# A change to a kernel

A Trainium2 kernel in raw Bass. Each change is traced through the code before it is run; then its result is given, and at the end why.

## The inputs

From the reference program:

~~~python
kernel_name = 'mk_lm_tower_d1_tok_ids1024_r4_4e2a29'
~~~

The reference program's inputs, by name, type and shape:

~~~text
x: int32 [4, 512]
L0_tok_weight: float32 [256, 50257]
L0_tok_bias: float32 [256]
L0_attn_x_r: float32 [1, 1, 256]
L0_attn_x_w: float32 [1, 1, 256]
L0_attn_x_k: float32 [1, 1, 256]
L0_attn_x_v: float32 [1, 1, 256]
L0_attn_x_a: float32 [1, 1, 256]
L0_attn_x_g: float32 [1, 1, 256]
L0_attn_w0: float32 [1, 1, 256]
L0_attn_w1: float32 [256, 64]
L0_attn_w2: float32 [64, 256]
L0_attn_a0: float32 [1, 1, 256]
L0_attn_a1: float32 [256, 64]
L0_attn_a2: float32 [64, 256]
L0_attn_v0: float32 [1, 1, 256]
L0_attn_v1: float32 [256, 32]
L0_attn_v2: float32 [32, 256]
L0_attn_g1: float32 [256, 128]
L0_attn_g2: float32 [128, 256]
L0_attn_k_k: float32 [1, 1, 256]
L0_attn_k_a: float32 [1, 1, 256]
L0_attn_r_k: float32 [4, 64]
L0_attn_Wr: float32 [256, 256]
L0_attn_Wk: float32 [256, 256]
L0_attn_Wv: float32 [256, 256]
L0_attn_Wo: float32 [256, 256]
L0_attn_ln_w: float32 [256]
L0_attn_ln_b: float32 [256]
L0_ffn_w_red: float32 [256, 16]
L0_ffn_wg: float32 [8, 16]
L0_ffn_W1: float32 [8, 256, 512]
L0_ffn_b1: float32 [8, 512]
L0_ffn_W2: float32 [8, 512, 256]
L0_ffn_b2: float32 [8, 256]
~~~

## The kernel

This version passes the check below. Parts that the changes do not touch are left out, as marked.

~~~python
import functools
from contextlib import ExitStack
import concourse.bass as bass
from concourse import mybir
F32 = mybir.dt.float32
U32 = mybir.dt.uint32
ALU = mybir.AluOpType
ACT = mybir.ActivationFunctionType
AX = mybir.AxisListType
B, T, C = 4, 512, 256
H, HS = 4, 64
L = 32
TILES = T // L
CH = 2
SLABS = TILES // CH
BLK = CH * B
NT = BLK * L
# ... lines 18 to 20 left out
E, HID, G = 8, 512, 16
HC = HID // 128
# ... lines 23 to 29 stand in the diff
LN_EPS, GN_EPS, KEY_LEAST = 1e-5, 0.00064, 1e-24
ORDER = """E.norm:3 E.turn:3 E.fold:3 E.mean:3
Q.X0:0 F.xn:2 P.norm:1 O.red:-1 Q.T0:0 P.v:1 Q.X1:0 P.lv:1 Q.T1:0 P.lwa:1 F.xT:2 O.yn:-1 N.st:-2
# ... lines 33 to 46 stand in the diff
    steps = [(step[:step.index(":")], int(step[step.index(":") + 1:])) for step in ORDER]
    least, most = min(ahead for _, ahead in steps), max(ahead for _, ahead in steps)
    for turn in range(-most, SLABS - 1):
        for step, ahead in steps:
            if 0 <= turn + ahead < SLABS:
                yield step, turn + ahead
    for step in LAST:
        yield step[:step.index(":")], int(step[step.index(":") + 1:])
def build(nc, table, tokens, tok_bias, consts, W, w1, w2, a1, a2, v1, v2, g1, g2, w_red, wg, W1, W2, b2, kept, out):
    ctx = ExitStack()
    with ctx:
        def sem(name):
            return ctx.enter_context(nc.semaphore(name))
        at = [0]
        WORDS = 52000
        arena = ctx.enter_context(nc.sbuf_tensor("arena", [128, WORDS], F32))
        def carve(*dims):
            n = 1
            for d in dims:
                n *= d
            flat = arena[:, at[0]:at[0] + n]
            at[0] += n
            assert at[0] <= WORDS, at[0]
            if len(dims) == 1:
                return flat
            names = "abcdef"[:len(dims)]
            return flat.rearrange(f"p ({' '.join(names)}) -> p {' '.join(names)}",
                                  **{k: d for k, d in zip(names[:-1], dims[:-1])})
        res = xn2 = carve(TILES, C)
        cst = {}
# ... lines 77 to 83 left out
        ln_w, ln_b = cst["ln_rows"][:, 0:C], cst["ln_rows"][:, C:2 * C]
# ... lines 85 to 88 left out
        stdev2, rstd2, less_mean2 = carve(TILES), carve(TILES), carve(TILES)
        eps_ln, eps_gn, lift = carve(1), carve(1), carve(1)
# ... lines 91 to 100 stand in the diff
        xT = carve(2, CH + 1, B * L)
        xx = carve(2, NT).rearrange("p a (b t) -> p a b t", b=BLK)
        mix = [carve(2, NT) for _ in range(3)]
# ... lines 104 to 117 left out
        ysq, yn, z = carve(CH, C), carve(CH, C), carve(CH, C)
        yvar, yrs = carve(UN), carve(UN)
        zT = carve(2, NT)
        attn_end = at[0]
        woT = carve(2, 2, 128)
        from_x, std1, low_x = carve(TILES, E), carve(TILES), carve(NT)
        W2_sb = carve(E * HC * C)
        b2_sb = carve(E * C)
# ... lines 126 to 144 stand in the diff
        x_sT = [carve(2, 128) for _ in range(2)]
        h_pre = [carve(HC, 128) for _ in range(2)]
        hT = [carve(HC, 128) for _ in range(2)]
        o_b, o_s = ([carve(C) for _ in range(2)] for _ in range(2))
        ps = ctx.enter_context(nc.psum_tensor("ps", [128, 8, 512], F32))
        names = """wg_sum wg_inv fold_ps fold_ok route_ps top_ok route consts_in bias_in wk_in wr_in weights_in ids_in rows_in0 rows_in1 rows_in zeroed m_half w_half s_half biased res_ok stats1_ok
        mom1_ok sd1_ok rstd1_ok lessm_ok xn_ok xT_ps xT_carry xT_ok xx_ok mix_ok k_ps kk_ok sq_ok r_ps v_ps v_ok lv_ps lv_ok
        vd_ok lwa_ps la_ok vga_ps a_ok t1_ok vg_ok vs_ok v2_ok wup_ps sig_ok lg_ps g_ps g_ok cum_ps invp_ok nrm_ps nmax_ok
        lnk_ok key_ok rk_ok ar_ok rt_ps rt_ok kP_ok bP_ok tokk_ps tokk_ok tokb_ps tokb_ok vsum_ok vmean_ok vc_ok rtv_ok
# ... lines 154 to 160 stand in the diff
        block = ctx.enter_context(nc.Block())
        def after(engine, name, n, most=None):
            if n > 0:
                engine.wait_ge(s[name], n if most is None else min(n, most))
        def quarter(b):
            return slice(L * b, L * b + L)
        def half(e):
# ... lines 168 to 174 left out
        def flat(x):
            return x.rearrange("p a b -> p (a b)")
# ... lines 177 to 179 left out
        def _(sp):
# ... lines 181 to 186 left out
            sp.dma_start(w_sb["v"], W[2]).then_inc(s["weights_in"], 16)
            for dst, src in ((v1_sb, v1), (w1_sb, w1), (a1_sb, a1), (g1_sb, g1)):
                sp.dma_start(dst, src[:, :, :]).then_inc(s["weights_in"], 16)
            for dst, src, rows in ((w2_sb, w2, 65), (a2_sb, a2, 128), (v2_sb, v2, 33), (g2_sb, g2, 128)):
                sp.dma_start(dst[0:rows, :], src[:, :]).then_inc(s["weights_in"], 16)
            sp.dma_start(wo_sb[:, :, 0:C], W[3]).then_inc(s["weights_in"], 16)
            sp.wait_ge(s["zero_ok"], 1)
            sp.dma_start(kept[0:1, :].rearrange("r (w x) -> r w x", w=2), zero_row[0:1, :].unsqueeze(1).broadcast_to([1, 2, C])).then_inc(s["trash_in"], 16)
            def keep(i):
                of = kept[1 + i * CH * 128:1 + (i + 1) * CH * 128, :].rearrange("(c p) (w x) -> p c w x", p=128, w=2)
# ... lines 197 to 203 stand in the diff
            sp.dma_start(b2_sb, b2[:, :]).then_inc(s["b2_in"], 16)
            for i in range(SLABS):
                keep(i)
            def load_w(q):
                if q >= WB:
                    sp.wait_ge(s["pre_ok"], q - WB + 1)
                e = sp.value_load(owner[0:1, q:q + 1], min_val=0, max_val=E - 1)
                sp.dma_start(W1_s[q % WB], W1[bass.ds(e, 1)].rearrange("e p x -> (e p) x")).then_inc(s[f"w1_in{q % WB}"], 16)
            sp.wait_ge(s["owner_u"], 1)
# ... lines 213 to 217 left out
        def _(pool):
# ... lines 219 to 227 left out
            def emit(step, i):
                n, par = i + 1, i % 2
                if step == "F.stats":
                    pool.wait_ge(s["biased"], n)
                    rows = res[:, i * CH:(i + 1) * CH, :]
                    P.tensor_tensor(rows, rows, bias_rows.unsqueeze(1).broadcast_to([128, CH, C]), ALU.add).then_inc(s["res_ok"], 1)
                elif step == "P.lv":
                    pool.wait_ge(s["v_ok"], n)
                    P.tensor_tensor(v2nd, v, v, ALU.subtract).then_inc(s["vd_ok"], 1)
                elif step == "P.vga":
                    pool.wait_ge(s["vg_ok"], n)
                    pool.wait_ge(s["vd_ok"], n)
                    P.tensor_tensor(v2nd, v2nd, vgate, ALU.mult).then_inc(s["vs_ok"], 1)
                    pool.wait_ge(s["vs_ok"], n)
                    P.tensor_tensor(v2nd, v2nd, v, ALU.add).then_inc(s["v2_ok"], 1)
                elif step == "P.g":
                    P.tensor_tensor(gw[par], gate, ln_w.unsqueeze(1).broadcast_to([128, CH, C]), ALU.mult)
                elif step == "P.vc":
                    pool.wait_ge(s["vmean_ok"], n)
                    P.tensor_tensor(per_unit(vc[par]), per_unit(v2nd), vmean.unsqueeze(2).broadcast_to([128, UN, HS]), ALU.subtract).then_inc(s["vc_ok"], 1)
                elif step == "P.q":
                    pool.wait_ge(s["rt_ok"], n)
                    P.tensor_tensor(per_unit(rtv), per_unit(v2nd), rt.unsqueeze(2).broadcast_to([128, UN, HS]), ALU.mult).then_inc(s["rtv_ok"], 1)
                    pool.wait_ge(s["rtv_ok"], n)
                    P.tensor_tensor(rtv, rtv, ln_b.unsqueeze(1).broadcast_to([128, CH, C]), ALU.add).then_inc(s["rtvb_ok"], 1)
                    pool.wait_ge(s["rtvb_ok"], n)
                    pool.wait_ge(s["g_ok"], n)
                    last = P.tensor_tensor(qg[par], rtv, gate, ALU.mult)
                    if i == SLABS - 1:
                        last.then_inc(s["qg_ok"], 1)
                elif step == "O.yn" and i < SLABS - 1:
                    pool.wait_ge(s["yn_ok"], n)
# ... lines 260 to 265 stand in the diff
                pool.indirect_dma_start(out=x_s[q % XB].rearrange("p w x -> p (w x)"), out_offset=None, in_=kept[:, :],
                                        in_offset=bass.IndirectOffsetOnAxis(ap=rows_u[:, q:q + 1], axis=0)
                                        ).then_inc(s[f"xs_in{q % XB}"], 16)
            pool.wait_ge(s["trash_in"], 16)
            pool.wait_ge(s["xn2_kept"], 16 * SLABS)
# ... lines 271 to 277 stand in the diff
                    fetch(q + XB)
                pool.indirect_dma_start(out=out[:, :], out_offset=bass.IndirectOffsetOnAxis(ap=out_u[:, q:q + 1], axis=0),
                                        in_=o_s[q % 2], in_offset=None).then_inc(s[f"o_out{q % 2}"], 16)
        @block.scalar
        def _(act):
            A = nc.scalar
# ... lines 284 to 289 stand in the diff
                    act.wait_ge(s["mom1_ok"], n)
                    A.activation(stdev[:, 0:CH], moments[:, 0:CH, 1], ACT.Ln, bias=eps_ln).then_inc(s["sd1_ok"], 1)
                    act.wait_ge(s["sd1_ok"], n)
                    A.activation(std1[:, i * CH:(i + 1) * CH], stdev[:, 0:CH], ACT.Exp, scale=0.5)
                    A.activation(rstd[:, 0:CH], stdev[:, 0:CH], ACT.Exp, scale=-0.5).then_inc(s["rstd1_ok"], 1)
# ... lines 295 to 390 left out
                elif step == "O.red":
                    act.wait_ge(s["yvar_ok"], n)
                    A.activation(yrs, yvar, ACT.Ln, scale=1.0 / HS, bias=eps_gn).then_inc(s["lny_ok"], 1)
                    act.wait_ge(s["lny_ok"], n)
                    A.activation(yrs, yrs, ACT.Exp, scale=-0.5).then_inc(s["yrs_ok"], 1)
                elif step == "N.rs":
                    rows = slice(i * CH, (i + 1) * CH)
                    act.wait_ge(s["mom2_ok"], n)
                    A.activation(stdev2[:, rows], moments2[:, rows, 1], ACT.Ln, bias=eps_ln).then_inc(s["sd2_ok"], 1)
                    act.wait_ge(s["sd2_ok"], n)
# ... lines 401 to 410 stand in the diff
                    act.wait_ge(s["wg_inv"], 1)
                    A.activation(wgs[0:E, 2:3], wgs[0:E, 1:2], ACT.Exp, scale=-0.5).then_inc(s["wg_inv"], 1)
                elif step == "E.turn" and i == 0:
                    act.wait_ge(s["fold_ps"], 1)
                    A.copy(wgT[0:G, :], ps[0:G, 4, 0:E]).then_inc(s["fold_ok"], 1)
                elif step == "E.fold" and i == 0:
                    act.wait_ge(s["fold_ps"], 2)
                    A.copy(flat(wl), ps[:, 4, 2 * E:4 * E]).then_inc(s["fold_ok"], 1)
                elif step == "E.out" and i == 0:
                    act.wait_ge(s["fold_ps"], 4)
                    A.copy(woT.rearrange("p a b x -> p (a b x)"), ps[:, 4, :]).then_inc(s["fold_ok"], 1)
                    act.wait_ge(s["fold_ps"], 5)
                    A.copy(wo_sb[:, :, C:C + E], ps[:, 6, 0:2 * E].rearrange("p (a e) -> p a e", a=2)).then_inc(s["fold_ok"], 1)
                elif step == "O.zT":
                    act.wait_ge(s["zT_ps"], n)
# ... lines 426 to 433 stand in the diff
                act.wait_ge(s["xsT_ps"], q + 1)
                if q >= 2:
                    act.wait_ge(s["h_ps"], q - 1)
                nc.scalar.copy(x_sT[b], ps[:, b, 0:256].rearrange("p (a t) -> p a t", a=2)).then_inc(s["xsT_ok"], 1)
            def gelu_h(q):
# ... lines 439 to 446 stand in the diff
                if q + 1 < SORTED:
                    gelu_h(q + 1)
        @block.vector
        def _(dve):
            V = nc.vector
            V.memset(zero_row, 0.0).then_inc(s["zero_ok"], 1)
# ... lines 453 to 459 stand in the diff
            V.memset(less_least, -KEY_LEAST)
# ... lines 461 to 470 left out
            V.tensor_scalar(less_k_a, head_of["k_a"], -1.0, 1.0, ALU.mult, ALU.add).then_inc(s["zeroed"], 1)
# ... lines 472 to 477 stand in the diff
                                                  scalar=mixed_by[MIXES[j]][:, p:p + 1],
# ... lines 479 to 481 left out
            def emit(step, i):
                n, par = i + 1, i % 2
                t_m, u_m = tu[par][:, 0], tu[par][:, 1]
                if step == "F.stats":
                    dve.wait_ge(*((s["rows_in"], 16 * (TILES - 2 * CH)) if i > 1 else (s[f"rows_in{i}"], 16 * CH)))
                    V.tensor_tensor(xn, res[:, i * CH:(i + 1) * CH, :], bias_rows.unsqueeze(1).broadcast_to([128, CH, C]), ALU.add).then_inc(s["biased"], 1)
# ... lines 488 to 590 left out
                    V.tensor_tensor(state_by, ps_state, state_by, ALU.add).then_inc(s["s_ok0"], 1)
# ... lines 592 to 600 left out
                elif step == "O.yn":
                    dve.wait_ge(s["yrs_ok"], n)
                    V.scalar_tensor_tensor(out=per_unit(yn), in0=ps[:, 5, :].rearrange("p (u x) -> p u x", u=UN), scalar=1.0,
                                           in1=yrs.unsqueeze(2).broadcast_to([128, UN, HS]), op0=ALU.mult, op1=ALU.mult).then_inc(s["yn_ok"], 1)
                    if i == SLABS - 1:
                        dve.wait_ge(s["yn_ok"], n)
                        dve.wait_ge(s["qg_ok"], 1)
                        V.tensor_tensor(yn, yn, gw[par], ALU.mult).then_inc(s["yg_ok"], 1)
                        dve.wait_ge(s["yg_ok"], n)
# ... lines 610 to 623 stand in the diff
                    dve.wait_ge(s["slab_ok"], n)
# ... lines 625 to 631 left out
                elif step == "N.lm":
                    rows = slice(i * CH, (i + 1) * CH)
# ... lines 634 to 636 left out
                elif step == "R.M":
                    j, first, past = CHOICES[i]
                    rows = slice(first, past)
# ... lines 640 to 648 left out
                    V.tensor_copy(topf[:, rows], topi[:, rows, 0]).then_inc(s["top_ok"], 1)
# ... lines 650 to 655 stand in the diff
                    dve.wait_ge(s["wg_sum"], 1)
                    V.reduce_sum(wgs[0:E, 0:1], wgsq[0:E, :], axis=AX.X).then_inc(s["wg_sum"], 1)
# ... lines 658 to 662 left out
                elif step == "E.mean" and i == 0:
                    dve.wait_ge(s["fold_ps"], 3)
                    V.scalar_tensor_tensor(out=wl, in0=ps[:, 5, 0:E].unsqueeze(1).broadcast_to([128, 2, E]), scalar=-1.0 / C, in1=wl,
# ... lines 666 to 731 stand in the diff
                V.tensor_tensor(h_pre[b], ps[:, 2 + b, :].rearrange("p (m t) -> p m t", m=HC),
                                W1_s[q % WB][:, 2 * HID:2 * HID + HC].unsqueeze(2).broadcast_to([128, HC, 128]), ALU.add).then_inc(s["pre_ok"], 1)
            def result(q):
# ... lines 735 to 737 left out
                V.tensor_tensor(o_b[b], ps[:, 6 + b, 0:C], b2_sb[:, bass.ds(e * C, C)], ALU.add).then_inc(s["ob_ok"], 1)
                dve.wait_ge(s["ob_ok"], q + 1)
                if q >= 2:
                    dve.wait_ge(s[f"o_out{b}"], 16 * (q // 2))
# ... lines 742 to 748 stand in the diff
# ... lines 749 to 751 left out
        def _(pe):
            pe.wait_ge(s["consts_in"], 16)
            pe.wait_ge(s["zeroed"], 1)
# ... lines 755 to 760 stand in the diff
                        last = mul(pair(ps[:, bank, :], h2), w[:, kt, h2 * 128:(h2 + 1) * 128], src[:, kt, :], start=kt == 0, stop=kt == 1)
# ... lines 762 to 776 left out
            def emit(step, i):
# ... lines 778 to 1097 left out
                elif step == "E.out" and i == 0:
# ... lines 1099 to 1105 left out
                    for kt in range(2):
# ... lines 1107 to 1135 stand in the diff
                pe.wait_ge(s[f"xs_in{q % XB}"], 16 * (q // XB + 1))
# ... lines 1137 to 1171 left out
def kernel(**inputs):
# ... lines 1173 to 1176 left out
    P = "L0_attn_"
    def two(w):
        return np.ascontiguousarray(w.reshape(2, 128, -1).transpose(1, 0, 2))
    row = np.arange(128)
# ... lines 1181 to 1189 left out
    made = {
# ... lines 1191 to 1197 left out
        "tile_rows": np.broadcast_to(128 * np.arange(TILES, dtype=f), (128, TILES)),
        "tile_no": np.broadcast_to(np.arange(SORTED, dtype=f), (128, SORTED)),
        "slots": np.broadcast_to(np.arange(128, dtype=f), (128, 128)),
        "spare_no": (1 + TILES * 128 + row[:, None] + 128 * np.arange(SORTED)[None, :]).astype(f),
        "row_no": (1 + row[:, None] + 128 * np.arange(TILES)[None, :]).astype(f),
        "iota": np.broadcast_to(np.arange(E, dtype=f), (128, E)),
# ... lines 1204 to 1209 stand in the diff
        "table": np.ascontiguousarray(a["L0_tok_weight"].T),
        "tokens": np.ascontiguousarray(a["x"].reshape(B, TILES, L).transpose(0, 2, 1).reshape(128, TILES)).view(np.uint32),
# ... lines 1212 to 1232 left out
~~~

## The check

Each version is built for the chip and then run in the instruction-level simulator with its race detector on. The run must end, and the outputs must be finite and agree with the reference within bounds. A version can fail by a data race, a semaphore race, a deadlock, NaN or inf, wrong values, a read of memory that it has not written, or a refusal by the build. The simulator fills memory that was never written with NaN and refuses most reads of bytes that still belong to an earlier tile. The race detector takes semaphore waits and drains, with what follows from them, as order. Queue order serves between TensorE's matmuls and transposes, except in the row-tile case below; on another engine it does not order a compute instruction's write after an earlier compute instruction's read, whatever the distance. It also counts as data races, when nothing orders them, two engines on one PSUM bank and 32-partition quadrant, reads included; two matmuls from different row tiles of one tiling mode into one bank and quadrant; and two Pool instructions in which different Q7 cores both read or both write the same 16 partitions, the cores being counted from each operand's start partition. A wait on an engine's compute instruction covers its earlier compute instructions. Most reads of SBUF or PSUM bytes last written under another tensor's name are refused, padding included.

## Change 1, to the kernel above

~~~diff
--- before.py
+++ after.py
@@ -23,7 +23,7 @@
 FT = 4
 FN = FT * 128
 WB, XB = 4, 8
-ROUTE = """scan_t more start tiles end base passed start2 place place2 place3 place_int slot_int slot base_no of_tile owner owner2 esum score spare""".split()
+ROUTE = """scan start place place2 rank rank_int slot_int slot blk ej esum_0 score_0 tot_b place_b more place2_b tiles rank_b end rank_int_b base slot_int_b both slot_b both2 blk_b sel_1 ej_b sel_2 passed owner owner2 esum score spare""".split()
 SORTED = TILES + E - 1
 DECAY = -0.6065306597126334
 LIFT, LN2 = 20, 0.6931471805599453
@@ -33,14 +33,17 @@
 Q.X2:0 P.vga:1 F.xx:2 Q.T2:0 P.key:1 P.wup:1 Q.W0:0 O.zT:-1 P.lg:1 E.out:1 N.rs:-2 Q.X3:0 P.cum:1 P.vc:1 N.lm:-2 P.decay:1 N.xn:-2
 Q.T3:0 P.rt:1 Q.A0:0 P.kP:1 P.ar:1 P.tokk:1 P.bP:1 Q.S0:0 P.k:2 P.M:1 F.stats:3 F.rstd:3 P.q:1 O.out:-1
 Q.W1:0 P.g:1 O.add:-1 Q.A1:0 P.tokb:1 P.masks:1 Q.S1:0 O.sq:0 P.r:2 """.split()
-LAST = """Q.X0:7 O.red:6 O.yn:6 Q.T0:7 N.st:5 Q.X1:7 N.rs:5 N.lm:5 Q.T1:7 O.zT:6 N.xn:5 Q.X2:7 Q.T2:7 Q.W0:7 O.out:6 O.add:6 Q.X3:7 N.st:6 Q.T3:7 N.rs:6 N.lm:6
-Q.A0:7 R.M:5 Q.S0:7 Q.W1:7 R.M:6 Q.A1:7 Q.S1:7 O.sq:7 N.xn:6 O.red:7 O.yn:7 O.zT:7 O.out:7 R.M:7 O.add:7 N.st:7 N.rs:7 N.lm:7 N.xn:7""".split()
+LAST = """Q.X0:7 U.1a:7 O.red:6 O.yn:6 Q.T0:7 U.2b:7 N.st:5 Q.X1:7 O.zT:6 N.rs:5 N.lm:5 R.M:5 Q.T1:7 N.xn:5 O.half:6 Q.X2:7 O.out:6 Q.T2:7 O.add:6 Q.W0:7 R.M:6 N.st:6
+Q.X3:7 R.P:7 N.rs:6 N.lm:6 Q.T3:7 U.1f:7 Q.A0:7 R.A:7 R.E:7 U.1g:7 Q.S0:7 U.1h:7 R.F:7 R.G0:7 Q.W1:7 R.G1:7 R.S0:7 Q.A1:7 R.G2:7 R.S1:7 Q.S1:7 O.sq:7 O.red:7 R.G3:7 R.S2:7
+R.S3:7 O.yn:7 N.xn:6 O.zT:7 O.out:7 R.M:7 O.add:7 N.st:7 N.rs:7""".split()
+GROUPS = [(0, 4), (4, 8), (8, 12), (12, 14), (14, 16)]
+EARLIER = 14
 CHOICES = {5: (0, 0, 12), 6: (1, 12, 14), 7: (2, 14, 16)}
 MIXES = ["x_k", "x_r", "x_v", "x_w", "x_a", "x_g"]
 HEADED = ["k_k", "k_a", "a0"]
 CONSTS = [("ident", 128), ("ones_bd", 128), ("tri", B * SL), ("within", 2 * L), ("pairs", L), ("eye", L), ("low", 4 * L), ("iota", E),
           ("before", 128), ("tile_rows", TILES), ("tile_no", SORTED), ("slots", 128), ("row_no", TILES), ("spare_no", SORTED), ("mixes", 2 * len(MIXES)), ("headed", 2 * len(HEADED)), ("r_k_of", H),
-          ("ln_rows", 2 * C)]
+          ("ln_rows", 2 * C), ("expert_of", E), ("tile_less", SORTED)]
 def routed(step):
     return ROUTE.index(step) + 1
 def turns():
@@ -91,10 +94,10 @@
         ids = carve(TILES).bitcast(U32)
         zero_row = carve(C)
         ident = cst["ident"]
+        wo_sb = carve(2, C + E)
         shared = at[0]
         bias_rows = carve(C)
         w_sb = {k: carve(2, C) for k in "rkv"}
-        wo_sb = carve(2, C + E)
         w1_sb, a1_sb, v1_sb, g1_sb = carve(2, 64), carve(2, 64), carve(2, 32), carve(2, 128)
         w2_sb, a2_sb, v2_sb, g2_sb = carve(C), carve(C), carve(C), carve(C)
         xn = carve(CH, C)
@@ -126,19 +129,22 @@
         wred_sb, wl = carve(2 * 128), carve(2, E)
         wg_sb, wgn, wgsq, wgT, wgs = carve(G), carve(G), carve(G), carve(E), carve(3)
         logits, ex, onehot = carve(TILES, E), carve(TILES, E), carve(TILES, E)
-        ones_sb, keep_e = carve(128), carve(E * TILES)
+        ones_sb, keep_e = carve(128), carve(E * EARLIER)
         top, topf = carve(TILES, E), carve(TILES)
         topi = carve(TILES, E).bitcast(U32)
         at[0] = shared
         esum, score = carve(TILES), carve(TILES)
-        upto_t, start_t = carve(E, TILES), carve(E, TILES)
-        more, tiles_e, end_e, base_e = carve(E, TILES), carve(E), carve(E), carve(E)
-        place_e, place_f, slot_f, first_f = carve(TILES, E), carve(TILES), carve(TILES), carve(TILES)
+        upto_t, start_t = carve(E, EARLIER), carve(E, EARLIER)
+        more, tiles_e, bounds, total_e = carve(E, TILES), carve(E), carve(2, E), carve(E)
+        base_e, end_e = bounds[:, 0], bounds[:, 1]
+        both, bound_of = carve(2, E), carve(2)
+        place_e, place_f, slot_f, block_f, place_of = carve(TILES, E), carve(TILES), carve(TILES), carve(TILES), carve(TILES)
         place_u, slot_u = carve(TILES).bitcast(U32), carve(TILES).bitcast(U32)
         passed, owner_f = carve(SORTED, E), carve(SORTED)
         owner = carve(SORTED).bitcast(U32)
-        at_slot = carve(TILES, 128)
-        of_tile, wanted = carve(TILES, SORTED), carve(TILES, 2, SORTED)
+        wanted, at_slot, row_at, score_at = (carve(TILES, 128) for _ in range(4))
+        by_place, chosen, chosen_2 = carve(2, 128), carve(SORTED), carve(SORTED)
+        xn_last = carve(CH, C)
         rows_u, out_u, row_score, spare_f = carve(SORTED).bitcast(U32), carve(SORTED).bitcast(U32), carve(SORTED), carve(SORTED)
         W1_s = [carve(2 * HID + HC) for _ in range(WB)]
         x_s = [carve(2, C) for _ in range(XB)]
@@ -154,7 +160,7 @@
         rtvb_ok m_ps nb_ok t0_ok u_ok x_ps x_ok t_ps t_ok w_ps w_ok sa_ps sa_ok s_ps y_ps s_ok0 s_sum s_ok1 ysq_ok yvar_ok
         lny_ok yrs_ok yn_ok yg_ok z_ok zT_ps zT_ok o_ps slab_ok zero_ok ffn_in b2_in w2_in stats2_ok mom2_ok sd2_ok rstd2_ok
         lessm2_ok xn2_ok wgn_ok qg_ok
-        logits_ok onehot_ok dif_ok exp_ok ffn_set trash_in res_kept xn2_kept wanted_ok slot_ok
+        logits_ok onehot_ok dif_ok exp_ok ffn_set trash_in res_kept xn2_kept lz_ps mask_ok row_ok score_ok lt_ok sel_ok
         lists_ok owner_u w1_in0 w1_in1 w1_in2 w1_in3 xs_in0 xs_in1 xs_in2 xs_in3 xs_in4 xs_in5 xs_in6 xs_in7 xsT_ps xsT_ok h_ps pre_ok act_ok o2_ps ob_ok o2_ok
         o_out0 o_out1""".split()
         s = {n: sem(n) for n in names}
@@ -197,7 +203,7 @@
                 sp.wait_ge(s["slab_ok"], i + 1)
                 sp.dma_start(of[:, :, 1, :], res[:, i * CH:(i + 1) * CH, :]).then_inc(s["res_kept"], 16)
                 sp.wait_ge(s["xn2_ok"], i + 1)
-                sp.dma_start(of[:, :, 0, :], xn2[:, i * CH:(i + 1) * CH, :]).then_inc(s["xn2_kept"], 16)
+                sp.dma_start(of[:, :, 0, :], xn_last if i == SLABS - 1 else xn2[:, i * CH:(i + 1) * CH, :]).then_inc(s["xn2_kept"], 16)
             sp.wait_ge(s["rows_in1"], 16 * CH)
             for e in range(E):
                 sp.dma_start(W2_sb[:, e * HC * C:(e + 1) * HC * C], W2[e]).then_inc(s["w2_in"], 16)
@@ -260,6 +266,12 @@
                     P.tensor_tensor(yn, yn, gw[par], ALU.mult).then_inc(s["yg_ok"], 1)
                     pool.wait_ge(s["yg_ok"], n)
                     P.tensor_tensor(z, yn, qg[par], ALU.add).then_inc(s["z_ok"], 1)
+                elif step[:3] == "R.G":
+                    g = int(step[3:])
+                    first, past = GROUPS[g]
+                    pool.wait_ge(s["mask_ok"], g + 1)
+                    P.tensor_tensor(row_at[:, first:past], at_slot[:, first:past], cst["row_no"][:, first:past].unsqueeze(2).broadcast_to([128, past - first, 128]),
+                                    ALU.mult).then_inc(s["row_ok"], 1)
             for step, i in turns():
                 emit(step, i)
             def fetch(q):
@@ -271,7 +283,7 @@
             pool.wait_ge(s["lists_ok"], 1)
             for q in range(XB):
                 fetch(q)
-            pool.wait_ge(s["lists_ok"], 3)
+            pool.wait_ge(s["lists_ok"], 2)
             for q in range(SORTED):
                 pool.wait_ge(s["o2_ok"], q + 1)
                 if q + XB < SORTED:
@@ -284,6 +296,13 @@
             A.preload_act_table_set("natural_log_exp_and_others")
             act.wait_ge(s["zeroed"], 2)
             act.wait_ge(s["consts_in"], 16)
+            def scored(g):
+                first, past = GROUPS[g]
+                act.wait_ge(s["route"], routed("score" if g == 4 else "score_0"))
+                act.wait_ge(s["mask_ok"], g + 1)
+                for t in range(first, past):
+                    last = A.activation(score_at[:, t], at_slot[:, t], ACT.Identity, scale=score[:, t:t + 1])
+                last.then_inc(s["score_ok"], 1)
             def emit(step, i):
                 n, par = i + 1, i % 2
                 if step == "F.rstd":
@@ -401,10 +420,18 @@
                     A.activation(rstd2[:, rows], stdev2[:, rows], ACT.Exp, scale=-0.5).then_inc(s["rstd2_ok"], 1)
                 elif step == "N.xn":
                     act.wait_ge(s["lessm2_ok"], n)
-                    act.wait_ge(s["res_kept"], 16 * n)
+                    if i < SLABS - 1:
+                        act.wait_ge(s["res_kept"], 16 * n)
+                    else:
+                        act.wait_ge(s["res_ok"], n)
                     for t in range(i * CH, (i + 1) * CH):
-                        last = A.activation(xn2[:, t, :], res[:, t, :], ACT.Identity, scale=rstd2[:, t:t + 1], bias=less_mean2[:, t:t + 1])
+                        last = A.activation(xn_last[:, t - i * CH, :] if i == SLABS - 1 else xn2[:, t, :], res[:, t, :], ACT.Identity, scale=rstd2[:, t:t + 1], bias=less_mean2[:, t:t + 1])
                     last.then_inc(s["xn2_ok"], 1)
+                elif step == "R.E":
+                    act.wait_ge(s["dif_ok"], 2)
+                    A.activation(ex[:, 0:EARLIER], ex[:, 0:EARLIER], ACT.Exp).then_inc(s["exp_ok"], 1)
+                elif step[:3] == "R.G":
+                    scored(int(step[3:]))
                 elif step == "E.norm" and i == 0:
                     act.wait_ge(s["wg_sum"], 3)
                     A.activation(wgs[0:E, 1:2], wgs[0:E, 1:2], ACT.Ln).then_inc(s["wg_inv"], 1)
@@ -426,8 +453,14 @@
                     A.copy(flat(zT), ps[:, 0 if i >= SLABS - 2 else 7, :]).then_inc(s["zT_ok"], 1)
             for step, i in turns():
                 emit(step, i)
-            act.wait_ge(s["dif_ok"], 2)
-            A.activation(ex, ex, ACT.Exp).then_inc(s["exp_ok"], 1)
+            emit("N.xn", SLABS - 1)
+            act.wait_ge(s["dif_ok"], 4)
+            A.activation(ex[:, EARLIER:], ex[:, EARLIER:], ACT.Exp).then_inc(s["exp_ok"], 1)
+            act.wait_ge(s["route_ps"], 3)
+            A.copy(by_place[:, 0], ps[:, 1, C:C + 128]).then_inc(s["lt_ok"], 1)
+            scored(4)
+            act.wait_ge(s["route_ps"], 5)
+            A.copy(by_place[:, 1], ps[:, 2, 0:128]).then_inc(s["lt_ok"], 1)
             A.preload_act_table_set("gelu_and_others")
             def copy_x(q):
                 b = q % 2
@@ -439,8 +472,8 @@
                 act.wait_ge(s["pre_ok"], q + 1)
                 nc.scalar.activation(hT[q % 2], h_pre[q % 2], ACT.Gelu).then_inc(s["act_ok"], 1)
             copy_x(0)
+            copy_x(1)
             gelu_h(0)
-            copy_x(1)
             for q in range(SORTED):
                 if q + 2 < SORTED:
                     copy_x(q + 2)
@@ -453,7 +486,7 @@
             V.memset(ones_sb, 1.0)
             V.memset(keep_e, 1.0).then_inc(s["ffn_set"], 1)
             dve.wait_ge(s["ffn_set"], 1)
-            V.memset(keep_e.rearrange("p (e t) -> p e t", t=TILES)[:, :, 0:1], 0.0).then_inc(s["ffn_set"], 1)
+            V.memset(keep_e.rearrange("p (e t) -> p e t", t=EARLIER)[:, :, 0:1], 0.0).then_inc(s["ffn_set"], 1)
             V.memset(eps_ln, LN_EPS)
             V.memset(eps_gn, GN_EPS)
             V.memset(lift, 0.5 * LIFT * LN2)
@@ -472,6 +505,14 @@
             dve.wait_ge(s["bias_in"], 16)
             state_by = state.rearrange("p (b e) h i -> p e b (h i)", e=2)
             ps_state = ps[:, 6:8, 0:C].rearrange("p e (b x) -> p e b x", b=2)
+            def wanted_by(g):
+                first, past = GROUPS[g]
+                V.scalar_tensor_tensor(out=wanted[:, first:past], in0=cst["slots"].unsqueeze(1).broadcast_to([128, past - first, 128]), scalar=128.0,
+                                       in1=place_of[:, first:past].unsqueeze(2).broadcast_to([128, past - first, 128]), op0=ALU.mult, op1=ALU.is_equal)
+            def slots_by(g):
+                first, past = GROUPS[g]
+                return V.tensor_tensor(at_slot[:, first:past], cst["slots"].unsqueeze(1).broadcast_to([128, past - first, 128]),
+                                       slot_f[:, first:past].unsqueeze(2).broadcast_to([128, past - first, 128]), ALU.is_equal)
             def mixed(j):
                 for p in range(2):
                     last = V.scalar_tensor_tensor(out=mix[j % 3][:, p, :], in0=xx[:, p].rearrange("p b t -> p (b t)"),
@@ -610,14 +651,19 @@
                         V.tensor_tensor(z, yn, qg[par], ALU.add).then_inc(s["z_ok"], 1)
                 elif step == "O.out":
                     rows = slice(i * CH, (i + 1) * CH)
-                    at = 2 if i >= SLABS - 2 else 6
                     dve.wait_ge(s["rt_ok"], n)
-                    dve.wait_ge(s["o_ps"], n)
-                    V.tensor_tensor(logits[:, rows, :], ps[:, at:at + CH, C:C + E], from_x[:, rows, :], ALU.add).then_inc(s["logits_ok"], 1)
+                    if i == SLABS - 1:
+                        dve.wait_ge(s["lz_ps"], 1)
+                        made = ps[:, 4, 0:CH * E].rearrange("p (t e) -> p t e", e=E)
+                    else:
+                        dve.wait_ge(s["o_ps"], n)
+                        at = 2 if i == SLABS - 2 else 6
+                        made = ps[:, at:at + CH, C:C + E]
+                    V.tensor_tensor(logits[:, rows, :], made, from_x[:, rows, :], ALU.add).then_inc(s["logits_ok"], 1)
                 elif step == "O.add":
                     dve.wait_ge(s["res_ok"], n)
                     dve.wait_ge(s["o_ps"], n)
-                    at = 2 if i >= SLABS - 2 else 6
+                    at = 2 if i == SLABS - 2 else 6
                     rows = res[:, i * CH:(i + 1) * CH, :]
                     V.tensor_tensor(rows, ps[:, at:at + CH, 0:C], rows, ALU.add).then_inc(s["slab_ok"], 1)
                 elif step == "N.st":
@@ -650,6 +696,52 @@
                     dve.wait_ge(s["top_ok"], 3 * j + 3)
                     V.tensor_tensor(onehot[:, rows, :], cst["iota"].unsqueeze(1).broadcast_to([128, past - first, E]),
                                     topf[:, rows].unsqueeze(2).broadcast_to([128, past - first, E]), ALU.is_equal).then_inc(s["onehot_ok"], 1)
+                elif step == "R.A":
+                    dve.wait_ge(s["route_ps"], 1)
+                    dve.wait_ge(s["ffn_set"], 2)
+                    dve.wait_ge(s["res_ok"], SLABS)
+                    dve.wait_ge(s["g_ok"], SLABS)
+                    dve.wait_ge(s["tokb_ok"], SLABS)
+                    rows = slice(0, EARLIER)
+                    counts = ps[:, 1, EARLIER * E:2 * EARLIER * E]
+                    V.tensor_tensor_scan(upto_t.rearrange("p e t -> p (e t)"), keep_e, counts, 0.0, ALU.mult, ALU.add).then_inc(s["route"], 1)
+                    dve.wait_ge(s["route"], routed("scan"))
+                    V.tensor_tensor(start_t, upto_t, counts.rearrange("p (e t) -> p e t", e=E), ALU.subtract).then_inc(s["route"], 1)
+                    dve.wait_ge(s["route"], routed("start"))
+                    V.tensor_tensor(place_e[:, rows], ps[:, 1, 0:EARLIER * E].rearrange("p (t e) -> p t e", e=E), start_t.rearrange("p e t -> p t e"),
+                                    ALU.add).then_inc(s["route"], 1)
+                    dve.wait_ge(s["route"], routed("place"))
+                    V.tensor_tensor(place_e[:, rows], place_e[:, rows], onehot[:, rows], ALU.mult).then_inc(s["route"], 1)
+                    dve.wait_ge(s["route"], routed("place2"))
+                    V.reduce_sum(place_f[:, rows], place_e[:, rows], axis=AX.X).then_inc(s["route"], 1)
+                    dve.wait_ge(s["route"], routed("rank"))
+                    V.tensor_copy(place_u[:, rows], place_f[:, rows]).then_inc(s["route"], 1)
+                    dve.wait_ge(s["route"], routed("rank_int"))
+                    V.tensor_scalar(slot_u[:, rows], place_u[:, rows], 127, None, ALU.bitwise_and).then_inc(s["route"], 1)
+                    dve.wait_ge(s["route"], routed("slot_int"))
+                    V.tensor_copy(slot_f[:, rows], slot_u[:, rows]).then_inc(s["route"], 1)
+                    dve.wait_ge(s["route"], routed("slot"))
+                    V.tensor_tensor(block_f[:, rows], place_f[:, rows], slot_f[:, rows], ALU.subtract).then_inc(s["route"], 1)
+                    dve.wait_ge(s["route"], routed("blk"))
+                    V.scalar_tensor_tensor(out=place_of[:, rows], in0=topf[:, rows], scalar=128.0 * TILES, in1=block_f[:, rows], op0=ALU.mult,
+                                           op1=ALU.add).then_inc(s["route"], 1)
+                elif step == "R.E":
+                    rows = slice(0, EARLIER)
+                    dve.wait_ge(s["rstd2_ok"], SLABS - 1)
+                    V.tensor_tensor(ex[:, rows], logits[:, rows], top[:, rows, 0:1].broadcast_to([128, EARLIER, E]), ALU.subtract).then_inc(s["dif_ok"], 1)
+                    dve.wait_ge(s["dif_ok"], 1)
+                    V.tensor_tensor(ex[:, rows], ex[:, rows], rstd2[:, rows].unsqueeze(2).broadcast_to([128, EARLIER, E]), ALU.mult).then_inc(s["dif_ok"], 1)
+                elif step == "R.F":
+                    rows = slice(0, EARLIER)
+                    dve.wait_ge(s["exp_ok"], 1)
+                    V.reduce_sum(esum[:, rows], ex[:, rows], axis=AX.X).then_inc(s["route"], 1)
+                    dve.wait_ge(s["route"], routed("esum_0"))
+                    V.reciprocal(score[:, rows], esum[:, rows]).then_inc(s["route"], 1)
+                elif step[:3] == "R.G":
+                    g = int(step[3:])
+                    dve.wait_ge(s["route"], routed("ej"))
+                    wanted_by(g)
+                    slots_by(g).then_inc(s["mask_ok"], 1)
                 elif step == "E.norm" and i == 0:
                     dve.wait_ge(s["ffn_in"], 32)
                     V.tensor_tensor(wgsq[0:E, :], wg_sb[0:E, :], wg_sb[0:E, :], ALU.mult).then_inc(s["wg_sum"], 1)
@@ -666,66 +758,75 @@
                                            op0=ALU.mult, op1=ALU.add).then_inc(s["fold_ok"], 1)
             for step, i in turns():
                 emit(step, i)
-            V.tensor_tensor(ex, logits, top[:, :, 0:1].broadcast_to([128, TILES, E]), ALU.subtract).then_inc(s["dif_ok"], 1)
-            dve.wait_ge(s["dif_ok"], 1)
-            V.tensor_tensor(ex, ex, rstd2.unsqueeze(2).broadcast_to([128, TILES, E]), ALU.mult).then_inc(s["dif_ok"], 1)
-            dve.wait_ge(s["ffn_set"], 2)
-            dve.wait_ge(s["route_ps"], 1)
-            V.tensor_tensor_scan(upto_t.rearrange("p e t -> p (e t)"), keep_e, ps[:, 4, 128:256], 0.0, ALU.mult, ALU.add).then_inc(s["route"], 1)
-            dve.wait_ge(s["route"], routed("scan_t"))
-            V.tensor_tensor(more, cst["tile_rows"].unsqueeze(1).broadcast_to([128, E, TILES]),
-                            upto_t[:, :, TILES - 1:TILES].broadcast_to([128, E, TILES]), ALU.is_lt).then_inc(s["route"], 1)
-            V.tensor_tensor(start_t, upto_t, ps[:, 4, 128:256].rearrange("p (e t) -> p e t", e=E), ALU.subtract).then_inc(s["route"], 1)
-            dve.wait_ge(s["route"], routed("more"))
+            def done(step):
+                dve.wait_ge(s["route"], routed(step))
+            late = slice(EARLIER, TILES)
+            last_count = upto_t[:, :, EARLIER - 1]
+            dve.wait_ge(s["route_ps"], 2)
+            V.tensor_tensor(total_e, ps[:, 3, CH * E:CH * E + E], last_count, ALU.add).then_inc(s["route"], 1)
+            V.tensor_tensor(place_e[:, late], ps[:, 3, 0:CH * E].rearrange("p (t e) -> p t e", e=E), last_count.unsqueeze(1).broadcast_to([128, CH, E]),
+                            ALU.add).then_inc(s["route"], 1)
+            emit("N.lm", SLABS - 1)
+            done("tot_b")
+            V.tensor_tensor(more, cst["tile_rows"].unsqueeze(1).broadcast_to([128, E, TILES]), total_e.unsqueeze(2).broadcast_to([128, E, TILES]),
+                            ALU.is_lt).then_inc(s["route"], 1)
+            done("place_b")
+            V.tensor_tensor(place_e[:, late], place_e[:, late], onehot[:, late], ALU.mult).then_inc(s["route"], 1)
+            V.tensor_tensor(ex[:, late], logits[:, late], top[:, late, 0:1].broadcast_to([128, CH, E]), ALU.subtract).then_inc(s["dif_ok"], 1)
+            done("more")
             V.reduce_sum(tiles_e, more, axis=AX.X).then_inc(s["route"], 1)
-            dve.wait_ge(s["route"], routed("tiles"))
+            done("place2_b")
+            V.reduce_sum(place_f[:, late], place_e[:, late], axis=AX.X).then_inc(s["route"], 1)
+            dve.wait_ge(s["dif_ok"], 3)
+            V.tensor_tensor(ex[:, late], ex[:, late], rstd2[:, late].unsqueeze(2).broadcast_to([128, CH, E]), ALU.mult).then_inc(s["dif_ok"], 1)
+            done("tiles")
             V.tensor_tensor_scan(end_e, ones_sb[:, 0:E], tiles_e, 0.0, ALU.mult, ALU.add).then_inc(s["route"], 1)
-            dve.wait_ge(s["route"], routed("end"))
+            done("rank_b")
+            V.tensor_copy(place_u[:, late], place_f[:, late]).then_inc(s["route"], 1)
+            done("end")
             V.tensor_tensor(base_e, end_e, tiles_e, ALU.subtract).then_inc(s["route"], 1)
+            done("rank_int_b")
+            V.tensor_scalar(slot_u[:, late], place_u[:, late], 127, None, ALU.bitwise_and).then_inc(s["route"], 1)
+            done("base")
+            V.tensor_tensor(both, bounds, cst["expert_of"].unsqueeze(1).broadcast_to([128, 2, E]), ALU.mult).then_inc(s["route"], 1)
+            done("slot_int_b")
+            V.tensor_copy(slot_f[:, late], slot_u[:, late]).then_inc(s["route"], 1)
+            done("both")
+            V.reduce_sum(bound_of, both, axis=AX.X).then_inc(s["route"], 1)
+            done("slot_b")
+            V.tensor_tensor(block_f[:, late], place_f[:, late], slot_f[:, late], ALU.subtract).then_inc(s["route"], 1)
+            done("both2")
+            V.tensor_tensor(chosen, cst["tile_less"], bound_of[:, 0:1].broadcast_to([128, SORTED]), ALU.is_equal).then_inc(s["route"], 1)
+            done("blk_b")
+            V.scalar_tensor_tensor(out=place_of[:, late], in0=topf[:, late], scalar=128.0 * TILES, in1=block_f[:, late], op0=ALU.mult,
+                                   op1=ALU.add).then_inc(s["route"], 1)
+            V.tensor_tensor(chosen_2, cst["tile_no"], bound_of[:, 1:2].broadcast_to([128, SORTED]), ALU.is_lt).then_inc(s["route"], 1)
+            slots_by(4).then_inc(s["mask_ok"], 1)
+            done("ej_b")
+            wanted_by(4)
+            dve.wait_ge(s["mask_ok"], 5)
+            V.tensor_tensor(row_at[:, late], at_slot[:, late], cst["row_no"][:, late].unsqueeze(2).broadcast_to([128, CH, 128]), ALU.mult).then_inc(s["mask_ok"], 1)
+            done("sel_2")
+            V.tensor_tensor(chosen, chosen, chosen_2, ALU.mult).then_inc(s["sel_ok"], 1)
             V.tensor_tensor(passed, end_e.unsqueeze(1).broadcast_to([128, SORTED, E]),
                             cst["tile_no"].unsqueeze(2).broadcast_to([128, SORTED, E]), ALU.is_le).then_inc(s["route"], 1)
-            dve.wait_ge(s["route"], routed("base"))
-            V.scalar_tensor_tensor(out=start_t, in0=base_e.unsqueeze(2).broadcast_to([128, E, TILES]), scalar=128.0, in1=start_t,
-                                   op0=ALU.mult, op1=ALU.add).then_inc(s["route"], 1)
-            dve.wait_ge(s["route"], routed("start2"))
-            V.tensor_tensor(place_e, ps[:, 4, 0:128].rearrange("p (t e) -> p t e", e=E), start_t.rearrange("p e t -> p t e"),
-                            ALU.add).then_inc(s["route"], 1)
-            dve.wait_ge(s["route"], routed("place"))
-            V.tensor_tensor(place_e, place_e, onehot, ALU.mult).then_inc(s["route"], 1)
-            dve.wait_ge(s["route"], routed("place2"))
-            V.reduce_sum(place_f, place_e, axis=AX.X).then_inc(s["route"], 1)
-            dve.wait_ge(s["route"], routed("place3"))
-            V.tensor_copy(place_u, place_f).then_inc(s["route"], 1)
-            dve.wait_ge(s["route"], routed("place_int"))
-            V.tensor_scalar(slot_u, place_u, 127, None, ALU.bitwise_and).then_inc(s["route"], 1)
-            dve.wait_ge(s["route"], routed("slot_int"))
-            V.tensor_copy(slot_f, slot_u).then_inc(s["route"], 1)
-            dve.wait_ge(s["route"], routed("slot"))
-            V.tensor_tensor(first_f, place_f, slot_f, ALU.subtract).then_inc(s["route"], 1)
-            dve.wait_ge(s["route"], routed("base_no"))
-            V.scalar_tensor_tensor(out=of_tile, in0=cst["tile_no"].unsqueeze(1).broadcast_to([128, TILES, SORTED]), scalar=128.0,
-                                   in1=first_f.unsqueeze(2).broadcast_to([128, TILES, SORTED]), op0=ALU.mult, op1=ALU.is_equal).then_inc(s["route"], 1)
+            done("passed")
             V.reduce_sum(owner_f, passed, axis=AX.X).then_inc(s["route"], 1)
-            dve.wait_ge(s["route"], routed("owner"))
+            done("owner")
             V.tensor_scalar(owner_f, owner_f, float(E - 1), None, ALU.min).then_inc(s["route"], 1)
-            dve.wait_ge(s["route"], routed("owner2"))
+            done("owner2")
             V.tensor_copy(owner, owner_f).then_inc(s["owner_u"], 1)
-            dve.wait_ge(s["exp_ok"], 1)
-            V.reduce_sum(esum, ex, axis=AX.X).then_inc(s["route"], 1)
-            V.tensor_tensor(wanted[:, :, 0, :], of_tile, cst["row_no"].unsqueeze(2).broadcast_to([128, TILES, SORTED]), ALU.mult)
-            dve.wait_ge(s["route"], routed("esum"))
-            V.reciprocal(score, esum).then_inc(s["route"], 1)
-            dve.wait_ge(s["route"], routed("score"))
-            V.tensor_tensor(wanted[:, :, 1, :], of_tile, score.unsqueeze(2).broadcast_to([128, TILES, SORTED]), ALU.mult).then_inc(s["wanted_ok"], 1)
-            for t in range(0, TILES, FT):
-                V.tensor_tensor(at_slot[:, t:t + FT, :], cst["slots"].unsqueeze(1).broadcast_to([128, FT, 128]),
-                                slot_f[:, t:t + FT].unsqueeze(2).broadcast_to([128, FT, 128]), ALU.is_equal).then_inc(s["slot_ok"], 1)
-            dve.wait_ge(s["route_ps"], 2)
+            dve.wait_ge(s["exp_ok"], 2)
+            V.reduce_sum(esum[:, late], ex[:, late], axis=AX.X).then_inc(s["route"], 1)
+            done("esum")
+            V.reciprocal(score[:, late], esum[:, late]).then_inc(s["route"], 1)
+            dve.wait_ge(s["route_ps"], 4)
             V.tensor_copy(rows_u, ps[:, 5, 0:SORTED]).then_inc(s["lists_ok"], 1)
-            V.tensor_copy(row_score, ps[:, 5, SORTED:2 * SORTED]).then_inc(s["lists_ok"], 1)
             V.scalar_tensor_tensor(out=spare_f, in0=ps[:, 5, 0:SORTED], scalar=0.0, in1=cst["spare_no"], op0=ALU.is_equal, op1=ALU.mult).then_inc(s["route"], 1)
-            dve.wait_ge(s["route"], routed("spare"))
+            done("spare")
             V.tensor_tensor(out_u, ps[:, 5, 0:SORTED], spare_f, ALU.add).then_inc(s["lists_ok"], 1)
+            dve.wait_ge(s["route_ps"], 6)
+            V.tensor_copy(row_score, ps[:, 4, 0:SORTED]).then_inc(s["lists_ok"], 1)
             def pre(q):
                 b = q % 2
                 dve.wait_ge(s["h_ps"], q + 1)
@@ -742,7 +843,7 @@
                 V.scalar_tensor_tensor(out=o_s[b], in0=o_b[b], scalar=row_score[:, q:q + 1], in1=x_s[q % XB][:, 1, :], op0=ALU.mult,
                                        op1=ALU.add).then_inc(s["o2_ok"], 1)
             dve.wait_ge(s["b2_in"], 16)
-            dve.wait_ge(s["lists_ok"], 2)
+            dve.wait_ge(s["lists_ok"], 3)
             pre(0)
             for q in range(SORTED):
                 if q + 1 < SORTED:
@@ -755,6 +856,20 @@
             mul = functools.partial(nc.tensor.matmul, skip_group_check=True)
             tri_1 = cst["tri"].rearrange("p (b x) -> p b x", b=B)[:, :, 0:L]
             r_k_of = cst["r_k_of"]
+            def unit(n):
+                pe.wait_ge(s["g_ok"], SLABS)
+                for _ in range(n):
+                    mul(ps[:, 0, 0:C], ident, ln_w, start=True, stop=True)
+            def output(at, c):
+                for kt in range(2):
+                    last = mul(ps[:, at + c, 0:C + E], zT[:, kt, c * 128:(c + 1) * 128], wo_sb[:, kt, :], start=kt == 0, stop=kt == 1)
+                return last
+            def places(g):
+                first, past = GROUPS[g]
+                for t in range(first, past):
+                    mul(ps[:, 1, C:C + 128], wanted[:, t], row_at[:, t], start=t == 0, stop=t == TILES - 1)
+                for t in range(first, past):
+                    mul(ps[:, 2, 0:128], wanted[:, t], score_at[:, t], start=t == 0, stop=t == TILES - 1)
             def headed(w, src, bank):
                 for h2 in range(2):
                     for kt in range(2):
@@ -1107,29 +1222,66 @@
                         for p in range(2):
                             last = mul(ps[:, 6, kt * E:(kt + 1) * E], woT[:, p, kt, :], wl[:, p, :], start=p == 0, stop=p == 1)
                     last.then_inc(s["fold_ps"], 1)
+                elif step[:2] == "U.":
+                    unit(int(step[2]))
+                elif step == "R.P":
+                    pe.wait_ge(s["onehot_ok"], 2)
+                    pe.wait_ge(s["tokb_ok"], SLABS)
+                    first = onehot[:, 0:EARLIER]
+                    mul(ps[:, 1, 0:EARLIER * E], cst["before"], first.rearrange("p t e -> p (t e)"), start=True, stop=True)
+                    mul(ps[:, 1, EARLIER * E:2 * EARLIER * E], ones_sb, first.rearrange("p t e -> p e t"), start=True, stop=True).then_inc(s["route_ps"], 1)
+                elif step[:3] == "R.S":
+                    g = int(step[3:])
+                    pe.wait_ge(s["slab_ok"], SLABS - 1)
+                    pe.wait_ge(s["mask_ok"], g + 1)
+                    pe.wait_ge(s["row_ok"], g + 1)
+                    pe.wait_ge(s["score_ok"], g + 1)
+                    places(g)
+                elif step == "O.half":
+                    pe.wait_ge(s["zT_ok"], n)
+                    after(pe, "logits_ok", i)
+                    output(2, 0)
                 elif step == "O.out":
+                    pe.wait_ge(s["zT_ok"], n)
+                    after(pe, "logits_ok", i)
                     if i < SLABS - 2:
-                        after(pe, "s_ok0", i + 2)
-                    if i == SLABS - 1:
-                        pe.wait_ge(s["slab_ok"], i)
-                    pe.wait_ge(s["zT_ok"], n)
-                    at = 2 if i >= SLABS - 2 else 6
-                    for c in range(CH):
-                        for kt in range(2):
-                            last = mul(ps[:, at + c, 0:C + E], zT[:, kt, c * 128:(c + 1) * 128], wo_sb[:, kt, :], start=kt == 0, stop=kt == 1)
+                        pe.wait_ge(s["s_ok0"], i + 2)
+                        output(6, 0)
+                        last = output(6, 1)
+                    elif i == SLABS - 2:
+                        last = output(2, 1)
+                    else:
+                        pe.wait_ge(s["s_ok0"], SLABS)
+                        for c in range(CH):
+                            for kt in range(2):
+                                last = mul(ps[:, 4, c * E:(c + 1) * E], zT[:, kt, c * 128:(c + 1) * 128], wo_sb[:, kt, C:C + E], start=kt == 0, stop=kt == 1)
+                        last.then_inc(s["lz_ps"], 1)
+                        output(6, 0)
+                        last = output(6, 1)
                     last.then_inc(s["o_ps"], 1)
             for step, i in turns():
                 emit(step, i)
             mm = nc.tensor.matmul
             pe.wait_ge(s["onehot_ok"], 3)
-            mm(ps[:, 4, 0:128], cst["before"], onehot.rearrange("p t e -> p (t e)"), start=True, stop=True)
-            mm(ps[:, 4, 128:256], ones_sb, onehot.rearrange("p t e -> p e t"), start=True, stop=True).then_inc(s["route_ps"], 1)
-            pe.wait_ge(s["wanted_ok"], 1)
-            for t in range(TILES):
-                if t % FT == 0:
-                    pe.wait_ge(s["slot_ok"], t // FT + 1)
-                last = mm(ps[:, 5, 0:2 * SORTED], at_slot[:, t, :], flat(wanted[:, t]), start=t == 0, stop=t == TILES - 1)
+            one, two = onehot[:, EARLIER], onehot[:, EARLIER + 1]
+            mul(ps[:, 3, 0:CH * E], cst["before"], onehot[:, EARLIER:].rearrange("p t e -> p (t e)"), start=True, stop=False)
+            mul(ps[:, 3, E:3 * E], ones_sb, one.unsqueeze(1).broadcast_to([128, 2, E]), start=False, stop=False)
+            mul(ps[:, 3, 2 * E:3 * E], ones_sb, two, start=False, stop=True).then_inc(s["route_ps"], 1)
+            unit(6)
+            pe.wait_ge(s["mask_ok"], 6)
+            for t in range(EARLIER, TILES):
+                last = mul(ps[:, 1, C:C + 128], wanted[:, t], row_at[:, t], start=False, stop=t == TILES - 1)
             last.then_inc(s["route_ps"], 1)
+            pe.wait_ge(s["lt_ok"], 1)
+            pe.wait_ge(s["sel_ok"], 1)
+            mm(ps[:, 5, 0:SORTED], by_place[:, 0], chosen, start=True, stop=True).then_inc(s["route_ps"], 1)
+            pe.wait_ge(s["score_ok"], 5)
+            for t in range(EARLIER, TILES):
+                last = mul(ps[:, 2, 0:128], wanted[:, t], score_at[:, t], start=False, stop=t == TILES - 1)
+            last.then_inc(s["route_ps"], 1)
+            pe.wait_ge(s["lt_ok"], 2)
+            mm(ps[:, 4, 0:SORTED], by_place[:, 1], chosen, start=True, stop=True).then_inc(s["route_ps"], 1)
+            unit(6)
             pe.wait_ge(s["w2_in"], 16 * E)
             def up_x(q):
                 b = q % 2
@@ -1204,6 +1356,8 @@
         "mixes": np.concatenate([a[P + v].reshape(2, 128).T for v in MIXES], axis=1),
         "headed": np.concatenate([a[P + v].reshape(2, 128).T for v in HEADED], axis=1),
         "r_k_of": np.concatenate([np.block([[heads[2 * h2][:, None], none], [none, heads[2 * h2 + 1][:, None]]]) for h2 in range(2)], axis=1),
+        "expert_of": (row[:, None] // TILES == np.arange(E)[None, :]).astype(f),
+        "tile_less": (np.arange(SORTED)[None, :] - row[:, None] % TILES).astype(f),
         "ln_rows": np.broadcast_to(np.concatenate([a[P + "ln_w"], a[P + "ln_b"]]), (128, 2 * C)),
     }
     arrays = {
~~~

### Trace

1. Hunks in order.
   - ROUTE is renamed to 35 entries. LAST gains U., R.P, R.A, R.E, R.F, R.G0-3, R.S0-3 and O.half, and loses N.lm:7 and N.xn:7. GROUPS, EARLIER=14 and two constants are added.
   - `wo_sb` moves ahead of `shared`. `keep_e` shrinks to 112 words.
   - The overlay gains row_at and score_at beside wanted and at_slot (2048 words each), by_place, chosen, chosen_2 and `xn_last`.
   - Semaphores lz_ps, mask_ok, row_ok, score_ok, lt_ok and sel_ok replace wanted_ok and slot_ok.
   - SP `keep(7)` stores `xn_last`. Pool builds row_at, and its wait on lists_ok drops from 3 to 2.
   - ACT gains `scored`. N.xn:7 waits on res_ok instead of res_kept. The exp is split, and two PSUM copies are added.
   - DVE gets routing in two parts, with slab 7 logits from bank 4 and its output from banks 6 and 7.
   - PE gains `unit` on bank 0 and `places` on banks 1 and 2. Late counts go to bank 3, lists to bank 5, scores to bank 4.

2. Do the `route` increments match ROUTE? R.A makes ten: scan, start, place, place2, rank, rank_int, slot_int, slot, blk, ej. R.F makes 11 and 12. The tail runs tot_b 13, place_b 14, more 15, place2_b 16, tiles 17, rank_b 18, end 19, rank_int_b 20, base 21, slot_int_b 22, both 23, slot_b 24, both2 25, blk_b 26, sel_1 27, ej_b 28, sel_2 29, passed 30, owner 31, owner2 32, esum 33, score 34, spare 35. Each `done` names the producer of its operand.

3. Other counts. route_ps: R.P 1, bank 3 gives 2, bank 1 gives 3, bank 5 gives 4, bank 2 gives 5, bank 4 gives 6. ACT waits 3 and 5; DVE waits 1, 2, 4 and 6. mask_ok: groups 0 to 3 give 1 to 4, `slots_by(4)` gives 5, late row_at gives 6, and PE waits 6, which also covers the earlier `wanted_by(4)`. lists_ok: rows_u 1, out_u 2, row_score 3. Pool scatters after 2 and DVE scales after 3. These agree.

4. Are the values the same? `place_of` = 2048·expert + 128·block, and `slots*128 ==` it gives m = 16·expert + block, at most 127. The first product is [m, slot]. `chosen[m, q]` holds where q - m%16 equals the base and q is below the end. The second product is therefore [slot, q], as the old list was. keep_e is viewed with t=14, so the scan restarts at each expert, and counts sit at columns 112:224.

5. Bank 3 accumulation. The first matmul sets columns 0:16. The second, with start=False, covers 8:24: it adds on 8:16 and overwrites 16:24, whose bits are clear. The third adds on 16:24. Per the Trainium skill's PSUM page, start clears the bits of the whole bank, and the later flags act per column. Columns 16:24 hold the totals of tiles 14 and 15, which is what `total_e` reads.

6. Banks 1 and 2 stay open across other steps. Bank 1 gets its start at t=0 in R.S0, after R.A has read the counts (mask_ok 1 follows R.A on DVE). Nothing printed starts bank 1 or 2 again before tile 15, because slab 7's output moved to banks 6 and 7. Bank 2's earlier reader, O.add:6, is covered by `slab_ok, SLABS - 1`. Which banks the Q steps use is left out.

7. Bank 0: U.1f follows O.half:6, which waits zT_ok 7, so ACT has finished with it. Earlier bank-0 readers before U.1a are in omitted lines. Banks 4, 6 and 7 at O.out:7 follow zT_ok 8, which depends on O.yn:7 and so on all earlier DVE work.

8. Deadlock? R.P needs onehot_ok 2 from R.M:6, earlier in LAST. R.F needs exp_ok 1 from R.E. R.S0 needs score_ok 1 from ACT R.G0, which needs route 12 from R.F. Every engine walks one order and each of these waits points back. N.lm:7 in the DVE tail needs rstd2_ok from N.rs:7, and ACT's N.xn:7 needs that N.lm. No cycle appears.

9. Overlay. With shared at 0: wanted 888-2936, at_slot 2936-4984, row_at 4984-7032, score_at 7032-9080, xn_last 9382-9894. Old tenants up to 6720 are bias_rows, weights, xn, xT, xx and mix. R.A waits `res_ok`, `g_ok` and `tokb_ok` at SLABS, which covers projection reads. Tenants beyond 6720 are left out, so nothing is claimed there. xn_last is written after lessm2_ok 8, when attention is over. Its SP read waits xn2_ok 8.

10. What did the removed wait carry? `res = xn2` is one buffer. The old N.xn waited `res_kept, 16 * n` before overwriting it. Slab 7 now writes xn_last, so no SBUF overwrite remains, and the in-place reason is gone. Did the wait also order anything in DRAM?

11. `keep(7)` issues two SP DMAs: after slab_ok 8, `of[:, :, 1, :]` from res with res_kept; after xn2_ok 8, `of[:, :, 0, :]` from xn_last with xn2_kept. Pool's gather reads `in_=kept[:, :]`, both halves of each row, into x_s. Its waits are trash_in 16, `pool.wait_ge(s["xn2_kept"], 16 * SLABS)` and lists_ok 1. There is none on res_kept.

12. Before the change: res_kept 128, then ACT N.xn:7, xn2_ok 8, SP's second DMA, xn2_kept 128, then the gather. The residual store was thus finished. For slabs 0 to 6 this chain still stands (res_kept 112 by N.xn:6). For slab 7, ACT waits `res_ok, n`, a Pool F.stats count met long before.

13. Could another path close it? Both stores leave SP, but the Trainium skill's DMA page says that two DMAs through one engine or queue are not ordered, and that only the full completion semaphore shows landed data. lists_ok 1 comes from DVE through PE and ACT. The printed steps on that path wait on counts such as route, mask, score, lt_ok, sel_ok and route_ps; the only printed res_kept wait near it is now limited to i < 7. SP's later value_load does not gate the Pool gathers. The path stays open: the write of kept columns C:2C for rows 1793-2048 is unordered with the gather.

14. Weighing: counts, values, banks and wait order hold where printed. The certain fault is a DRAM race between slab 7's res_kept store and the first `fetch`, present on every schedule because no semaphore joins them. In practice the store may land early and give right values, but the race detector goes by order. Omitted overlay tenants are a lesser risk, also of the race kind. The forecast is a data race on `kept`.

Verdict before the run: it fails with a data race (chance of passing: 10 in 100).

### Result

The version passed the check. It also gave the right result on a Trainium2 chip.

## Why change 1 passed

A near version failed with a data race:

~~~text
PsumBankConflict: PSUM bank conflict (core 0): Activation READ(ps) and the earlier PE WRITE(ps) both use PSUM bank 0, partitions 0-31, and nothing orders them: the earlier instruction is PE instruction #5110 and engine Activation is only synchronized with PE instructions through #5109.
Prior Instruction I-8814 :  PE Matmult wait:S[g_ok]>=8 out=[dt.float32@ps_set:[[4096, 128], [1, 256]]] in=[dt.float32@arena_set+5228:[[52000, 128], [1, 256]], dt.float32@arena_set+4096:[[52000, 128], [1, 128]]] start_tensor_calc=True stop_tensor_calc=True tile_size=(128, 128) tile_position=(0, 0) 
[cut]
~~~

From that version to this one:

~~~diff
--- before.py
+++ after.py
@@ -36,5 +36,5 @@
 LAST = """Q.X0:7 U.1a:7 O.red:6 O.yn:6 Q.T0:7 U.2b:7 N.st:5 Q.X1:7 O.zT:6 N.rs:5 N.lm:5 R.M:5 Q.T1:7 N.xn:5 O.half:6 Q.X2:7 O.out:6 Q.T2:7 O.add:6 Q.W0:7 R.M:6 N.st:6
 Q.X3:7 R.P:7 N.rs:6 N.lm:6 Q.T3:7 U.1f:7 Q.A0:7 R.A:7 R.E:7 U.1g:7 Q.S0:7 U.1h:7 R.F:7 R.G0:7 Q.W1:7 R.G1:7 R.S0:7 Q.A1:7 R.G2:7 R.S1:7 Q.S1:7 O.sq:7 O.red:7 R.G3:7 R.S2:7
-R.S3:7 O.yn:7 N.xn:6 O.zT:7 U.1p:7 O.out:7 R.M:7 O.add:7 N.st:7 N.rs:7""".split()
+R.S3:7 O.yn:7 N.xn:6 O.zT:7 O.out:7 R.M:7 O.add:7 N.st:7 N.rs:7""".split()
 GROUPS = [(0, 4), (4, 8), (8, 12), (12, 14), (14, 16)]
 EARLIER = 14
~~~

The tightest place is PSUM bank 0 in the last slab. At i = 7 ACT's `O.zT` reads it: `A.copy(flat(zT), ps[:, 0 if i >= SLABS - 2 else 7, :])`. `unit` writes the same bank and waits only for `pe.wait_ge(s["g_ok"], SLABS)`.

The near version had `U.1p:7` between `O.zT:7` and `O.out:7`. The message shows that single matmul: `wait:S[g_ok]>=8`, 256 columns, PE #5110, while ACT is synchronized only through #5109. Here the step is gone. The next `unit` on PE is `unit(6)` in the tail, behind `O.out:7` with `pe.wait_ge(s["zT_ok"], n)`, n = 8, so the copy has ended. `U.1f:7` likewise follows `O.half:6`, which waits for zT_ok 7. The deciding rule, one bank and quadrant not used by two engines unordered, is in the check, the message and the Trainium skill's PSUM page.

The slab 7 residual store, which the trace called a race, was accepted. The likely ground is the DMA page's rule that a semaphore increment lands only after every earlier write from that SDMA engine: `xn2_kept` at 128 waits on SP's last store, issued after the residual one, and both stores span 128 partitions and so use all 16 engines. The simulator pass does not settle that on the chip; the chip run gave the right result, which is no guarantee of order.

The trace in hindsight. The forecast was wrong. Step 13 went wrong: from "two DMAs through one engine or queue are not ordered" it took that the race detector must refuse the gather. It stopped at that sentence, without testing the DMA page's rule that a semaphore increment lands only after every earlier write from that SDMA engine. In `keep`, the `res_kept` store is issued before the `xn2_kept` store on the same SP, and Pool waits for the latter's full `16 * SLABS`. Step 14's "certain" and "on every schedule" were therefore too strong.

Step 7 closed bank 0 for `U.1f` but never visited the tail's `unit(6)` against the slab 7 `O.zT` copy. `pe.wait_ge(s["zT_ok"], n)` in `O.out` closes that. The numbers in steps 2, 3 and 9 recount correctly.

To carry over. When filler matmuls are placed among existing PE steps, check each against the last reader of its PSUM bank and find the wait that precedes it in PE order. When a completion wait is dropped for a DMA, judge the check by its stated ordering rule and the chip by the DMA page, separately.
